# A change to a kernel

A Trainium2 kernel in Tile for eight cores. Each change is traced through the code before it is run; then its result is given, and at the end why.

## The inputs

From the reference program:

~~~python
kernel_name = 'mk_prb_d1_jaxref_r8_17d16a'
~~~

The reference program's inputs, by name, type and shape, before any split over the cores:

~~~text
L0_attn_hidden_states: bfloat16 [2, 2048, 256]
L0_attn_slope_rate: bfloat16 [16, 1, 1]
L0_attn_w_qkv: bfloat16 [6144, 256]
L0_attn_w_gate: bfloat16 [2048, 256]
L0_attn_w_out: bfloat16 [256, 2048]
L0_attn_norm_w: bfloat16 [2048]
L0_ffn_router_w: bfloat16 [256, 64]
L0_ffn_router_bias: bfloat16 [64]
L0_ffn_wg: bfloat16 [64, 256, 64]
L0_ffn_wu: bfloat16 [64, 256, 64]
L0_ffn_wd: bfloat16 [64, 64, 256]
L0_ffn_swg: bfloat16 [2, 256, 256]
L0_ffn_swu: bfloat16 [2, 256, 256]
L0_ffn_swd: bfloat16 [2, 256, 256]
~~~

## The kernel

This version passes the check below.

~~~python
from concourse import mybir, bass, masks
BF = mybir.dt.bfloat16
F32 = mybir.dt.float32
F16 = mybir.dt.float16
U16 = mybir.dt.uint16
U32 = mybir.dt.uint32
I32 = mybir.dt.int32
ACTF = mybir.ActivationFunctionType
ALU = mybir.AluOpType
AX = mybir.AxisListType
ALL = ("core_a", "core_b", "hbm")
GROUP = [list(range(8))]
def input_shard_spec():
    return {
        "L0_attn_hidden_states": ("core_a", None, None),
        "L0_attn_slope_rate": (ALL, None, None),
        "L0_attn_w_qkv": (ALL, None),
        "L0_attn_w_gate": (ALL, None),
        "L0_attn_w_out": (None, ALL),
        "L0_attn_norm_w": (ALL,),
    }
NX = 32
NXS = 8
NB = 64 + NX
def kernel(tc, ins, outs):
    nc = tc.nc
    i_ = {k[3:]: v for k, v in ins.items()}
    out = outs[0][:, :, :]
    SYNC = mybir.DependencyInfo(mybir.DependencyClass.Sync, mybir.DependencyReason.DATA)
    with tc.sbuf_pool(name="const", bufs=1) as cp, \
         tc.sbuf_pool(name="work", bufs=2) as wp, \
         tc.tile_pool(name="dram", bufs=1, space=bass.MemoryType.DRAM) as dp, \
         tc.psum_pool(name="psA", bufs=5) as pp, \
         tc.psum_pool(name="psM", bufs=3) as pm:
        def B(dt=F32, shape=(128, 512)):
            return pp.tile(list(shape), dt, name="B", tag="B")
        def M(dt=F32, shape=(128, 512)):
            return pm.tile(list(shape), dt, name="M", tag="M")
        wgu = cp.tile([128, 2, 64, 2, 64], BF, name="wgu")
        wd = cp.tile([128, 32, 256], BF, name="wd")
        wgx = cp.tile([128, 2, NXS, 2, 64], BF, name="wgx")
        wdx = cp.tile([128, NXS // 2, 256], BF, name="wdx")
        x_sb = cp.tile([128, 4, 256], BF, name="x_sb")
        xv = i_["attn_hidden_states"][0, :, :].rearrange("(s k p) d -> k p s d", k=4, p=128)
        pid = nc.sync.partition_id()
        kq = nc.sync.snap(pid % 4)
        nc.sync.dma_start(out=x_sb[:, 0], in_=xv[bass.ds(kq, 1), :, 0].rearrange("k p d -> p (k d)"))
        nc.sync.dma_start(out=x_sb[:, 1:4], in_=xv[bass.ds(kq, 1), :, 1:4].rearrange("k p s d -> p (k s) d"))
        sl_l = cp.tile([128, 2], BF, name="sl_l")
        nc.scalar.dma_start(out=sl_l[:], in_=i_["attn_slope_rate"][:, :, :].rearrange("a b c -> (a b c)").partition_broadcast(128))
        wqkv_l = wp.tile([128, 6, 256], BF, name="wqkv_l", tag="recv")
        nc.sync.dma_start(out=wqkv_l[:], in_=i_["attn_w_qkv"][:, :].rearrange("(j p) f -> p j f", p=128))
        wgo_l = wp.tile([128, 4, 256], BF, name="wgo_l", tag="recv")
        wga_l, wo_l = wgo_l[:, 0:2], wgo_l[:, 2:4]
        nc.sync.dma_start(out=wga_l, in_=i_["attn_w_gate"][:, :].rearrange("(j p) f -> p j f", p=128))
        nw_l = cp.tile([128, 2], BF, name="nw_l")
        nc.scalar.dma_start(out=nw_l[:], in_=i_["attn_norm_w"][:].rearrange("(h p) -> p h", p=128))
        nc.sync.dma_start(out=wo_l, in_=i_["attn_w_out"][:, :].rearrange("(j p) f -> p j f", p=128))
        rw_l = cp.tile([128, 2, 64], BF, name="rw_l")
        nc.sync.dma_start(out=rw_l[:], in_=i_["ffn_router_w"][:, :].rearrange("(p c) e -> p c e", c=2))
        rb_l = cp.tile([128, 64], BF, name="rb_l")
        nc.sync.dma_start(out=rb_l[:], in_=i_["ffn_router_bias"][:].partition_broadcast(128))
        swgu = wp.tile([128, 2, 2, 2, 256], BF, name="swgu", tag="every")
        swd = wp.tile([128, 4, 256], BF, name="swd", tag="every")
        xn = wp.tile([128, 4, 256], F32, name="xn", tag="part", bufs=1)
        xnb = wp.tile([128, 4, 256], BF, name="xnb", tag="qk0")
        xnT = cp.tile([128, 2, 512], BF, name="xnT")
        xnI = cp.tile([128, 512, 2], BF, name="xnI")
        xlo = wp.tile([128, 4, 256], F16, name="xlo", tag="qk1")
        xloT = wp.tile([128, 2, 512], F16, name="xloT", tag="v_sb")
        xall0 = cp.tile([128, 8, 2, 128], BF, name="xall0")
        xall1 = cp.tile([128, 8, 2, 384], BF, name="xall1")
        mv = cp.tile([128, 4, 2], F32, name="mv")
        rs = cp.tile([128, 4], F32, name="rs")
        send1 = cp.tile([128, 2, 384], BF, name="send1")
        send0 = cp.tile([128, 2, 128], BF, name="send0")
        def ln_stats(t):
            st = wp.tile([128, 6], F32, name="st", bufs=4)
            nc.vector.bn_stats(out=st[:], in_=x_sb[:, t, :])
            nc.vector.bn_aggr(out=mv[:, t, :], in_=st[:])
        def ln_rstd(ta, n):
            nc.vector.tensor_scalar(out=rs[:, ta], in0=mv[:, ta, 1], scalar1=1e-5, scalar2=None, op0=ALU.add)
            nc.gpsimd.tensor_tensor(out=rs[:, ta], in0=rs[:, ta], in1=mhalf[:, 0:n], op=ALU.pow)
        def ln_norm(t, o, eng):
            eng.tensor_scalar(out=o[:, t, :], in0=x_sb[:, t, :], scalar1=mv[:, t, 0:1], scalar2=rs[:, t:t + 1],
                              op0=ALU.subtract, op1=ALU.mult)
        def ln_send(tt, sd, xa):
            xp = B(BF, (128, 2, len(tt) * 128))
            for c in range(2):
                for j, t in enumerate(tt):
                    nc.tensor.transpose(xp[:, c, j * 128:(j + 1) * 128], xnb[:, t, c:256:2], identb[:])
            nc.vector.tensor_copy(out=sd[:], in_=xp[:])
            with tc.collective(replica_groups=GROUP, shared_outs=[xa[:]], sems=1, stream="in%d" % tt[0]) as cc:
                cc.remote_dma_broadcast_einops(xa[:], sd[:], remote_sem=cc.sems[0], repeat="R p c t -> S p R c t")
                trig = cc.last_trigger
                cc.wait_inc(cc.sems[0], 16, acquire=[xa[:]])
            return trig
        wqkT = cp.tile([128, 2, 2, 2, 128], BF, name="wqkT")
        wvT = cp.tile([128, 2, 2, 128], BF, name="wvT")
        wgaT = cp.tile([128, 2, 2, 128], BF, name="wgaT")
        woT = cp.tile([128, 2, 256], BF, name="woT")
        def weights_qkv(h):
            w1 = B(BF, (128, 6, 128))
            for j in range(3):
                for c in range(2):
                    nc.tensor.transpose(w1[:, j * 2 + c, :], wqkv_l[:, h * 3 + j, c:256:2], identb[:])
            w1v = w1[:].rearrange("p (j c) o -> p j c o", j=3)
            nc.scalar.copy(out=wqkT[:, h], in_=w1v[:, 0:2])
            nc.scalar.copy(out=wvT[:, :, h], in_=w1v[:, 2])
        def weights_gate_out():
            w2 = B(BF, (128, 8, 128))
            for h in range(2):
                for c in range(2):
                    nc.tensor.transpose(w2[:, h * 2 + c, :], wga_l[:, h, c:256:2], identb[:])
                    nc.tensor.transpose(w2[:, 4 + h * 2 + c, :], wo_l[:, c, h * 128:(h + 1) * 128], identb[:])
            nc.scalar.copy(out=wgaT[:].rearrange("p h c o -> p (h c) o"), in_=w2[:, 0:4])
            for h in range(2):
                nc.scalar.activation(out=woT[:, h, :].rearrange("p (c o) -> p c o", c=2), in_=w2[:, 4 + 2 * h:6 + 2 * h],
                                     func=ACTF.Copy, scale=nw[:, h:h + 1])
        mhalf = cp.tile([128, 4], F32, name="mhalf")
        identb = cp.tile([128, 128], BF, name="identb")
        identh = cp.tile([128, 128], F16, name="identh")
        ones = cp.tile([128, 128], BF, name="ones")
        nsl = cp.tile([128, 2], F32, name="nsl")
        nw = cp.tile([128, 2], F32, name="nw")
        idx_ij = cp.tile([128, 128], F32, name="idx_ij")
        idx_i1 = cp.tile([128, 128], F32, name="idx_i1")
        idx_k = cp.tile([128, 1], F32, name="idx_k")
        dmask = cp.tile([128, 2, 128], BF, name="dmask")
        qdec = cp.tile([128, 2, 128], BF, name="qdec")
        kdec = cp.tile([128, 2], F32, name="kdec")
        lam = cp.tile([128, 2], F32, name="lam")
        warm = cp.tile([128, 2], F32, name="warm")
        ET = mybir.EngineType
        with tc.high_priority(), tc.manual_schedule(engines={ET.DVE, ET.Pool, ET.PE, ET.Activation}):
            wm0 = wp.tile([128, 512], BF, name="wm0", tag="sg")
            nc.vector.memset(wm0[:], 0.0)
            nc.vector.memset(mhalf[:], -0.5)
            masks.make_identity(nc, identb[:])
            nc.gpsimd.iota(idx_k[:], pattern=[[0, 1]], base=127, channel_multiplier=-1, allow_small_or_imprecise_dtypes=True)
            nc.gpsimd.iota(idx_i1[:], pattern=[[1, 128]], base=1, channel_multiplier=0, allow_small_or_imprecise_dtypes=True)
            nc.gpsimd.iota(idx_ij[:], pattern=[[1, 128]], base=0, channel_multiplier=-1, allow_small_or_imprecise_dtypes=True)
            nc.gpsimd.tensor_scalar(out=idx_ij[:], in0=idx_ij[:], scalar1=0.0, scalar2=None, op0=ALU.max)
            nc.vector.memset(ones[:], 1.0)
            nc.vector.tensor_scalar(out=nsl[:], in0=sl_l[:], scalar1=-1.0, scalar2=None, op0=ALU.mult)
            nc.scalar.activation(out=lam[:], in_=nsl[:], func=ACTF.Exp, scale=128.0)
            for h in range(2):
                nc.scalar.activation(out=kdec[:, h:h + 1], in_=idx_k[:], func=ACTF.Exp, scale=nsl[:, h:h + 1])
                nc.scalar.activation(out=qdec[:, h, :], in_=idx_i1[:], func=ACTF.Exp, scale=nsl[:, h:h + 1])
            for h in range(2):
                nc.scalar.activation(out=dmask[:, h, :], in_=idx_ij[:], func=ACTF.Exp, scale=nsl[:, h:h + 1])
            nc.scalar.activation(out=warm[:], in_=dmask[:, 1, 0:2], func=ACTF.Silu)
            wmp = M()
            def warm_pe(n):
                for i in range(n):
                    nc.tensor.matmul(wmp[:], lhsT=identb[:], rhs=wm0[:], start=True, stop=True)
            warm_pe(9)
            ln_stats(0)
            ln_rstd(slice(0, 1), 1)
            ln_stats(1)
            ln_norm(0, xnb, nc.vector)
            ln_stats(2)
            ln_send([0], send0, xall0)
            weights_qkv(0)
            weights_qkv(1)
            warm_pe(4)
            ln_stats(3)
            ln_rstd(slice(1, 4), 3)
            for h in range(2):
                nc.gpsimd.affine_select(out=dmask[:, h, :], in_=dmask[:, h, :], pattern=[[1, 128]],
                                        compare_op=ALU.is_ge, fill=0.0, base=0, channel_multiplier=-1)
            ln_norm(0, xn, nc.vector)
            nc.vector.tensor_scalar(out=nw[:], in0=nw_l[:], scalar1=0.5, scalar2=None, op0=ALU.mult)
            for t in (1, 2, 3):
                ln_norm(t, xnb, nc.vector)
            trig = ln_send([1, 2, 3], send1, xall1)
            weights_gate_out()
            nc.gpsimd.tensor_copy(out=identh[:], in_=identb[:])
            for t in (1, 2, 3):
                ln_norm(t, xn, nc.vector)
            nc.vector.tensor_tensor(out=xlo[:], in0=xn[:], in1=xnb[:], op=ALU.subtract)
            rb32 = cp.tile([128, 64], F32, name="rb32")
            nc.gpsimd.tensor_copy(out=rb32[:], in_=rb_l[:])
            ut = cp.tile([128, 128], BF, name="ut")
            nc.gpsimd.affine_select(out=ut[:], in_=ones[:], pattern=[[1, 128]], compare_op=ALU.is_gt, fill=0.0,
                                    base=0, channel_multiplier=-1)
            i64 = cp.tile([128, 64], F32, name="i64")
            i64h = cp.tile([128, 64], F16, name="i64h")
            tih = cp.tile([128, 4, 4], F16, name="tih")
            nc.gpsimd.iota(i64[:], pattern=[[1, 64]], base=0, channel_multiplier=0, allow_small_or_imprecise_dtypes=True)
            nc.gpsimd.tensor_copy(out=i64h[:], in_=i64[:])
            inb = cp.tile([128, NB], F16, name="inb")
            nc.gpsimd.iota(inb[:], pattern=[[1, NB]], base=0, channel_multiplier=0, allow_small_or_imprecise_dtypes=True)
            ident8 = cp.tile([64, 4, 8, 16], BF, name="ident8")
            nc.gpsimd.tensor_copy(out=ident8[:], in_=identb[0:64, 0:64].rearrange("p (a b) -> p a b", a=4).unsqueeze(2).to_broadcast([64, 4, 8, 16]))
            tid2 = cp.tile([128, 4], F32, name="tid2")
            nc.gpsimd.iota(tid2[:], pattern=[[256, 4]], base=0, channel_multiplier=2, allow_small_or_imprecise_dtypes=True)
            econ = cp.tile([128, 4, 4], F32, name="econ")
            nc.gpsimd.memset(econ[:], 2.718281828459045)
            hbd = []
            for i in range(3):
                t_ = cp.tile([128, 4, 128], BF, name="hbd%d" % i)
                nc.gpsimd.memset(t_[:], 0.0)
                hbd.append(t_)
        def after_ag(dma):
            tc.add_manual_dep(dma.ins, trig.ins.name, SYNC, reason="bulk loads follow the token exchange")
        def xk(s, r, c):
            return xall0[:, r, c, :] if s == 0 else xall1[:, r, c, (s - 1) * 128:s * 128]
        base = cp.tile([128, 4, 256], F32, name="base")
        fin = cp.tile([128, 4, 256], BF, name="fin")
        y_d = dp.tile([NB * 64, 256], BF, name="y_d")
        state = [None, None]
        stb = [None, None]
        vs = {}
        U = {}
        def stage_a(s, h):
            u = U[s, h] = {}
            qk = []
            for j in range(2):
                t_ = wp.tile([128, 2, 512], BF, name="qk%d" % j)
                for b in range(2):
                    p = B(F32, (128, 4, 128))
                    for c in range(2):
                        nc.tensor.matmul(p[:], lhsT=wqkT[:, h, j, c, :], rhs=xk(s, slice(4 * b, 4 * b + 4), c), start=c == 0, stop=c == 1)
                    nc.scalar.activation(out=t_[:, b], in_=p[:].rearrange("p k i -> p (k i)"), func=ACTF.Silu)
                qk.append(t_)
            u["q"], u["k"] = qk
            if h == 0:
                v_sb = vs[s] = wp.tile([128, 2, 4, 2, 128], BF, name="v_sb", tag="v_sb")
                for b in range(2):
                    for k2 in range(2):
                        vp = B(F32, (128, 2, 256))
                        for k in range(2):
                            for c in range(2):
                                nc.tensor.matmul(vp[:, k, :], lhsT=xk(s, 4 * b + k2 * 2 + k, c),
                                                 rhs=wvT[:, c].rearrange("p h o -> p (h o)"), start=c == 0, stop=c == 1)
                        nc.scalar.activation(out=v_sb[:, b, 2 * k2:2 * k2 + 2].rearrange("p k h e -> p k (h e)"), in_=vp[:], func=ACTF.Silu)
            qd = u["qd"] = wp.tile([128, 8, 128], BF, name="qd")
            (nc.gpsimd if s < 2 else nc.vector).tensor_tensor(out=qd[:], in0=u["q"][:].rearrange("p b (k i) -> p (b k) i", i=128),
                                    in1=qdec[:, h:h + 1, :].to_broadcast([128, 8, 128]), op=ALU.mult)
            th = u["th"] = wp.tile([128, 2, 512], BF, name="th")
            for b in range(2):
                gp = B(F32, (128, 4, 128))
                for c in range(2):
                    nc.tensor.matmul(gp[:], lhsT=wgaT[:, h, c, :], rhs=xk(s, slice(4 * b, 4 * b + 4), c), start=c == 0, stop=c == 1)
                nc.scalar.activation(out=th[:, b], in_=gp[:].rearrange("p k i -> p (k i)"), func=ACTF.Tanh, scale=0.5)
        def late(s, h):
            return M if 2 * s + h >= 5 else B
        def stage_b(s, h):
            u = U[s, h]
            q, k_, v_sb = u["q"], u["k"], vs[s]
            kt = late(s, h)(BF, (128, 8, 128))
            for m in range(8):
                nc.tensor.transpose(kt[:, m, :], k_[:, m // 4, (m % 4) * 128:(m % 4 + 1) * 128], identb[:])
            kd = wp.tile([128, 8, 128], BF, name="kd")
            if s == 0 or (s, h) == (1, 0):
                nc.scalar.activation(out=kd[:], in_=kt[:], func=ACTF.Copy, scale=kdec[:, h:h + 1])
            else:
                nc.vector.tensor_scalar(out=kd[:], in0=kt[:], scalar1=kdec[:, h:h + 1], scalar2=None, op0=ALU.mult)
            smk = u["smk"] = wp.tile([128, 2, 4, 128], BF, name="smk")
            for b in range(2):
                sp = late(s, h)(F32, (128, 4, 128))
                for k in range(4):
                    sl = slice(k * 128, (k + 1) * 128)
                    nc.tensor.matmul(sp[:, k], lhsT=k_[:, b, sl], rhs=q[:, b, sl], start=True, stop=True)
                nc.vector.tensor_tensor(out=smk[:, b], in0=sp[:], in1=dmask[:, h:h + 1, :].to_broadcast([128, 4, 128]), op=ALU.mult)
            Ps = []
            for k2 in range(2):
                P = late(s, h)(F32, (128, 2, 2, 128))
                for k in range(2):
                    for b in range(2):
                        kk = 2 * k2 + k
                        u["last"] = nc.tensor.matmul(P[:, k, b], lhsT=kd[:, b * 4 + kk, :], rhs=v_sb[:, b, kk, h, :], start=True, stop=True)
                Ps.append(P)
            u["st"] = []
            for k in range(4):
                u["st"].append(stb[h])
                if s == 3 and k == 3:
                    continue
                Pk = Ps[k // 2][:, k % 2]
                st_n = wp.tile([128, 2, 128], F32, name="st%d" % h, bufs=2)
                if state[h] is None:
                    nc.vector.tensor_copy(out=st_n[:], in_=Pk)
                else:
                    nc.vector.scalar_tensor_tensor(out=st_n[:], in0=state[h][:], scalar=lam[:, h:h + 1], in1=Pk,
                                                   op0=ALU.mult, op1=ALU.add)
                sb_n = wp.tile([128, 2, 128], BF, name="sb%d" % h, bufs=5)
                nc.scalar.copy(out=sb_n[:], in_=st_n[:])
                state[h], stb[h] = st_n, sb_n
        def stage_c(s, h):
            u = U[s, h]
            v_sb, smk, qd = vs[s], u["smk"], u["qd"]
            if s == 3:
                o, w = fw[h]
                if h == 0:
                    U[s, "part"] = wp.tile([128, 2064], BF, name="part", bufs=1)
                part = U[s, "part"][:, o:o + 8 * w].rearrange("p (S f) -> p S f", S=8)[:, :, 0:128]
            else:
                if h == 0:
                    U[s, "part"] = wp.tile([128, 8, 258], BF, name="part", bufs=1)
                part = U[s, "part"][:, :, h * 128:(h + 1) * 128]
            sq = u["sq"] = wp.tile([128, 2, 512], BF, name="sq")
            for b in range(2):
                op = late(s, h)()
                for k in range(4):
                    sl = slice(k * 128, (k + 1) * 128)
                    st_k = u["st"][k]
                    nc.tensor.matmul(op[:, sl], lhsT=v_sb[:, b, k, h, :], rhs=smk[:, b, k], start=True, stop=st_k is None)
                    if st_k is not None:
                        nc.tensor.matmul(op[:, sl], lhsT=st_k[:, b, :], rhs=qd[:, b * 4 + k, :], start=False, stop=True)
                nc.scalar.activation(out=sq[:, b], in_=op[:], func=ACTF.Square)
                nc.vector.scalar_tensor_tensor(out=part[:, 4 * b:4 * b + 4], in0=u["th"][:, b].rearrange("p (k i) -> p k i", k=4), scalar=1.0,
                                               in1=op[:].rearrange("p (k i) -> p k i", k=4), op0=ALU.add, op1=ALU.mult)
        def stage_d(s):
            part = U[s, "part"]
            ss = B(F32, (128, 8))
            for m in range(8):
                sl = slice((m % 4) * 128, (m % 4 + 1) * 128)
                for h in range(2):
                    nc.tensor.matmul(ss[:, m:m + 1], lhsT=U[s, h]["sq"][:, m // 4, sl], rhs=ones[:, 0:1], start=h == 0, stop=h == 1)
            nc.vector.tensor_copy(out=part[:, :, 256], in_=ss[:])
            nc.vector.tensor_tensor(out=part[:, :, 257], in0=ss[:], in1=part[:, :, 256], op=ALU.subtract)
            recv = U[s, "recv"] = wp.tile([128, 8, 258], BF, name="recv")
            with tc.collective(replica_groups=GROUP, shared_outs=[recv[:]], sems=1, stream="a2a%d" % s) as cc:
                cc.remote_dma_broadcast_einops(recv[:], part[:], remote_sem=cc.sems[0], rearrange="R p S f -> S p R f")
                cc.wait_inc(cc.sems[0], 16, acquire=[recv[:]])
        def rsqrt(x):
            yi = wp.tile([128, 1], I32, name="yi")
            t = wp.tile([128, 1], F32, name="yt")
            y = wp.tile([128, 1], F32, name="y")
            nc.vector.tensor_single_scalar(out=yi[:], in_=x[:].bitcast(I32), scalar=1, op=ALU.logical_shift_right)
            nc.vector.tensor_scalar(out=y[:].bitcast(I32), in0=yi[:], scalar1=-1.0, scalar2=1597463007.0, op0=ALU.mult, op1=ALU.add)
            for _ in range(3):
                nc.vector.tensor_scalar(out=t[:], in0=y[:], scalar1=y[:], scalar2=x[:], op0=ALU.mult, op1=ALU.mult)
                nc.vector.tensor_scalar(out=t[:], in0=t[:], scalar1=-0.5, scalar2=1.5, op0=ALU.mult, op1=ALU.add)
                nc.vector.tensor_tensor(out=y[:], in0=y[:], in1=t[:], op=ALU.mult)
            return y
        def reduce(s):
            recv = U[s, "recv"]
            ssum = wp.tile([128, 1], F32, name="ssum")
            nc.vector.reduce_sum(out=ssum[:], in_=recv[:, :, 256:258], axis=AX.XY)
            nc.vector.tensor_scalar(out=ssum[:], in0=ssum[:], scalar1=1.0 / 2048, scalar2=1e-6, op0=ALU.mult, op1=ALU.add)
            if s < 2:
                ssum = rsqrt(ssum)
            else:
                nc.gpsimd.tensor_tensor(out=ssum[:], in0=ssum[:], in1=mhalf[:, 0:1], op=ALU.pow)
            ap = B(F32, (128, 256))
            for r in range(8):
                for h in range(2):
                    nc.tensor.matmul(ap[:], lhsT=recv[:, r, h * 128:(h + 1) * 128], rhs=woA[:, r, h, :], start=r + h == 0, stop=r + h == 8)
            nc.vector.scalar_tensor_tensor(out=base[:, s], in0=ap[:], scalar=ssum[:], in1=base[:, s],
                                           op0=ALU.mult, op1=ALU.add)
        def publish(s):
            every = wp.tile([128, 8, 256], BF, name="every", tag="v_sb" if s == 2 else "every")
            with tc.collective(replica_groups=GROUP, shared_outs=[every[:]], sems=1, stream="out%d" % s) as cc:
                cc.remote_dma_broadcast_einops(every[:], fin[:, s], remote_sem=cc.sems[0], repeat="R p f -> S p R f")
                cc.wait_inc(cc.sems[0], 16, acquire=[every[:]])
            ov = out.rearrange("b (s k p) d -> s p b k d", s=4, p=128)
            for b in range(2):
                nc.sync.dma_start(out=ov[s, :, b], in_=every[:, 4 * b:4 * b + 4])
        fw = ((0, 128), (1024, 130))
        def last_send(h):
            s = 3
            if h == 0:
                U[s, "recv"] = wp.tile([128, 2064], BF, name="recv")
            o, w = fw[h]
            pv, rv = (U[s, n][:, o:o + 8 * w].rearrange("p (S f) -> p S f", S=8) for n in ("part", "recv"))
            if h == 1:
                ss = B(F32, (128, 8))
                for m in range(8):
                    sl = slice((m % 4) * 128, (m % 4 + 1) * 128)
                    for i in range(2):
                        nc.tensor.matmul(ss[:, m:m + 1], lhsT=U[s, i]["sq"][:, m // 4, sl], rhs=ones[:, 0:1], start=i == 0, stop=i == 1)
                nc.vector.tensor_copy(out=pv[:, :, 128], in_=ss[:])
                nc.vector.tensor_tensor(out=pv[:, :, 129], in0=ss[:], in1=pv[:, :, 128], op=ALU.subtract)
            with tc.collective(replica_groups=GROUP, shared_outs=[rv], sems=1, stream="last%d" % h) as cc:
                cc.remote_dma_broadcast_einops(rv, pv, remote_sem=cc.sems[0], rearrange="R p S f -> S p R f")
                cc.wait_inc(cc.sems[0], 16, acquire=[rv])
        def last_reduce_publish():
            s = 3
            rv = [U[s, "recv"][:, o:o + 8 * w].rearrange("p (S f) -> p S f", S=8) for o, w in fw]
            ssum = wp.tile([128, 1], F32, name="ssum")
            every = wp.tile([128, 8, 2, 128], BF, name="every", tag="every")
            ov = out.rearrange("b (s k p) d -> s p b k d", s=4, p=128)
            ap = [B(F32, (128, 128)) for f in range(2)]
            for f in range(2):
                for r in range(8):
                    nc.tensor.matmul(ap[f][:], lhsT=rv[0][:, r, :], rhs=woA[:, r, 0, f * 128:(f + 1) * 128], start=r == 0, stop=False)
            wm = M()
            for i in range(8):
                nc.tensor.matmul(wm[:], lhsT=identb[:], rhs=xnT[:, 0, :], start=True, stop=True)
            nc.vector.reduce_sum(out=ssum[:], in_=rv[1][:, :, 128:130], axis=AX.XY)
            nc.vector.tensor_scalar(out=ssum[:], in0=ssum[:], scalar1=1.0 / 2048, scalar2=1e-6, op0=ALU.mult, op1=ALU.add)
            nc.gpsimd.tensor_tensor(out=ssum[:], in0=ssum[:], in1=mhalf[:, 0:1], op=ALU.pow)
            for f in range(2):
                fs = slice(f * 128, (f + 1) * 128)
                for r in range(8):
                    nc.tensor.matmul(ap[f][:], lhsT=rv[1][:, r, 0:128], rhs=woA[:, r, 1, fs], start=False, stop=r == 7)
                fo = cp.tile([128, 128], BF, name="fo%d" % f)
                nc.vector.scalar_tensor_tensor(out=fo[:], in0=ap[f][:], scalar=ssum[:], in1=base[:, s, fs], op0=ALU.mult, op1=ALU.add)
                with tc.collective(replica_groups=GROUP, shared_outs=[every[:, :, f]], sems=1, stream="lastout%d" % f) as cc:
                    cc.remote_dma_broadcast_einops(every[:, :, f], fo[:], remote_sem=cc.sems[0], repeat="R p f -> S p R f")
                    cc.wait_inc(cc.sems[0], 16, acquire=[every[:, :, f]])
            for b in range(2):
                eng = nc.sync if b == 0 else nc.scalar
                eng.dma_start(out=ov[s, :, b], in_=every[:, 4 * b:4 * b + 4].rearrange("p k f d -> p k (f d)"))
        stage_a(0, 0)
        woA = cp.tile([128, 8, 2, 256], BF, name="woA")
        with tc.collective(replica_groups=GROUP, shared_outs=[woA[:]], sems=1, stream="wo") as cc:
            cc.remote_dma_broadcast_einops(woA[:], woT[:], remote_sem=cc.sems[0], repeat="R p h f -> S p R h f")
            cc.wait_inc(cc.sems[0], 16, acquire=[woA[:]])
        after_ag(nc.sync.dma_start(out=swgu[:, 0], in_=i_["ffn_swg"][:, :, :].rearrange("s (p c) h -> p s c h", c=2)))
        after_ag(nc.sync.dma_start(out=swgu[:, 1], in_=i_["ffn_swu"][:, :, :].rearrange("s (p c) h -> p s c h", c=2)))
        after_ag(nc.sync.dma_start(out=swd[:], in_=i_["ffn_swd"][:, :, :].rearrange("s (j p) d -> p (s j) d", p=128)))
        with tc.high_priority():
            xq = B(F16, (128, 2, 512))
            for c in range(2):
                for t in range(4):
                    nc.tensor.transpose(xq[:, c, t * 128:(t + 1) * 128], xlo[:, t, c:256:2], identh[:])
            nc.vector.tensor_copy(out=xloT[:], in_=xq[:])
            nc.gpsimd.tensor_copy(out=xnI[:, 0:128].rearrange("p t c -> p c t"), in_=send0[:])
            nc.gpsimd.tensor_copy(out=xnI[:, 128:512].rearrange("p t c -> p c t"), in_=send1[:])
            nc.gpsimd.tensor_copy(out=xnT[:, :, 0:128], in_=send0[:])
            nc.gpsimd.tensor_copy(out=xnT[:, :, 128:512], in_=send1[:])
            lg = M(F32, (128, 4, 64))
            for t in range(4):
                for c in range(2):
                    hi = send0[:, c, :] if t == 0 else send1[:, c, (t - 1) * 128:t * 128]
                    nc.tensor.matmul(lg[:, t, :], lhsT=hi, rhs=rw_l[:, c, :], start=c == 0, stop=False)
                for c in range(2):
                    nc.tensor.matmul(lg[:, t, :], lhsT=xloT[:, c, t * 128:(t + 1) * 128], rhs=rw_l[:, c, :], start=False, stop=c == 1)
            lgs = cp.tile([128, 4, 64], F32, name="lgs")
            lb = cp.tile([128, 4, 64], F32, name="lb")
            top = cp.tile([128, 4, 8], F32, name="top")
            tix = cp.tile([128, 4, 8], U32, name="tix")
            tif = cp.tile([128, 4, 4], F32, name="tif")
            mx = cp.tile([128, 4], F32, name="mx")
            sm = cp.tile([128, 4], F32, name="sm")
            oh = cp.tile([128, 4, 4, 64], F16, name="oh")
            tmp = wp.tile([128, 4, 4, 64], F32, name="tmp", tag="big", bufs=1)
            ck = cp.tile([128, 4, 4], F32, name="ck")
            slot = cp.tile([128, 4, 4], F32, name="slot")
            mask = cp.tile([128, 4, 64], BF, name="mask")
            BC = [128, 4, 4, 64]
            nc.vector.tensor_tensor(out=lb[:], in0=lg[:], in1=rb32[:].unsqueeze(1).to_broadcast([128, 4, 64]), op=ALU.add)
            nc.scalar.copy(out=lgs[:], in_=lg[:])
            sm2 = cp.tile([128, 4, 2], F32, name="sm2")
            mone = cp.tile([128, 4], F32, name="mone")
            nc.gpsimd.memset(mone[:], -1.0)
            for t in range(4):
                nc.vector.max(out=top[:, t, :], in_=lb[:, t, :])
                nc.vector.max_index(out=tix[:, t, :], in_max=top[:, t, :], in_values=lb[:, t, :])
            nc.vector.tensor_copy(out=tih[:], in_=tix[:, :, 0:4])
            nc.vector.tensor_copy(out=tif[:], in_=tix[:, :, 0:4])
            nc.vector.tensor_tensor(out=oh[:], in0=i64h[:].unsqueeze(1).unsqueeze(1).to_broadcast(BC),
                                    in1=tih[:].unsqueeze(3).to_broadcast(BC), op=ALU.is_equal)
            m2 = wp.tile([128, 4, 2, 64], F16, name="m2", tag="sg")
            nc.vector.tensor_tensor(out=m2[:], in0=oh[:, :, 0:2], in1=oh[:, :, 2:4], op=ALU.add)
            nc.vector.tensor_tensor(out=mask[:], in0=m2[:, :, 0], in1=m2[:, :, 1], op=ALU.add)
            pos = M(F32, (128, 4, 64))
            nc.tensor.matmul(pos[:], lhsT=ut[:], rhs=mask[:], start=True, stop=False)
            for n in (3, 2, 1):
                nc.tensor.matmul(pos[:, 4 - n:4, :], lhsT=ones[:], rhs=mask[:, 0:n, :], start=False, stop=n == 1)
            cnt = M(F32, (128, 1))
            for t in range(4):
                nc.tensor.matmul(cnt[0:64, :], lhsT=mask[:, t, :], rhs=ones[:, 0:1], start=t == 0, stop=t == 3)
            cnti = cp.tile([64, 1], I32, name="cnti")
            ext = cp.tile([64, 1], BF, name="ext")
            nc.vector.tensor_scalar(out=cnti[:], in0=cnt[0:64, :], scalar1=63.0, scalar2=None, op0=ALU.add)
            nc.vector.tensor_single_scalar(out=cnti[:], in_=cnti[:], scalar=6, op=ALU.logical_shift_right)
            nc.vector.tensor_scalar(out=ext[:], in0=cnti[:], scalar1=-1.0, scalar2=0.0, op0=ALU.add, op1=ALU.max)
            extb = cp.tile([64, 128], BF, name="extb")
            nc.vector.tensor_copy(out=extb[:], in_=ext[:].to_broadcast([64, 128]))
            xe = M(F32, (128, 128))
            nc.tensor.matmul(xe[:, 0:65], lhsT=extb[:], rhs=ut[0:64, 0:65], start=True, stop=True)
            nc.tensor.matmul(xe[0:64, 66:67], lhsT=ut[0:64, 1:65], rhs=ext[:], start=True, stop=True)
            incl = cp.tile([64, 1], F32, name="incl")
            nc.vector.tensor_copy(out=incl[:], in_=xe[0:64, 66:67])
            own = cp.tile([64, NX], BF, name="own")
            nc.vector.tensor_scalar(out=own[:], in0=i64[0:64, 0:NX], scalar1=incl[:], scalar2=None, op0=ALU.is_ge)
            Ae = cp.tile([128, 64], F32, name="Ae")
            nc.vector.scalar_tensor_tensor(out=Ae[:], in0=xe[:, 0:64], scalar=63.0, in1=i64[:], op0=ALU.add, op1=ALU.subtract)
            xtot = cp.tile([128, 1], I32, name="xtot")
            nc.vector.tensor_copy(out=xtot[:], in_=xe[:, 64:65])
            exps = M(F32, (128, NX))
            nc.tensor.matmul(exps[:], lhsT=ones[0:64, :], rhs=own[:], start=True, stop=True)
            exid = cp.tile([128, NX], I32, name="exid")
            nc.vector.tensor_scalar(out=exid[:], in0=exps[:], scalar1=63.0, scalar2=None, op0=ALU.min)
            t1 = wp.tile([128, 4, 64], F32, name="t1", tag="sg")
            nc.vector.scalar_tensor_tensor(out=t1[:], in0=pos[:], scalar=64.0, in1=Ae[:].unsqueeze(1).to_broadcast([128, 4, 64]),
                                           op0=ALU.is_ge, op1=ALU.mult)
            nc.vector.scalar_tensor_tensor(out=t1[:], in0=t1[:], scalar=64.0, in1=pos[:], op0=ALU.mult, op1=ALU.add)
            nc.gpsimd.tensor_tensor(out=tmp[:], in0=oh[:], in1=t1[:].unsqueeze(2).to_broadcast(BC), op=ALU.mult)
            nc.vector.reduce_sum(out=slot[:], in_=tmp[:], axis=AX.X)
            nc.vector.scalar_tensor_tensor(out=slot[:], in0=tif[:], scalar=64.0, in1=slot[:], op0=ALU.mult, op1=ALU.add)
            sloti = cp.tile([128, 4, 4], U32, name="sloti")
            rowi = cp.tile([128, 4, 4], U32, name="rowi")
            coli = cp.tile([128, 4, 4], U32, name="coli")
            rowf = cp.tile([128, 4, 4], F16, name="rowf")
            colf = cp.tile([128, 4, 4], F16, name="colf")
            nc.vector.tensor_copy(out=sloti[:], in_=slot[:])
            nc.vector.tensor_single_scalar(out=rowi[:], in_=sloti[:], scalar=63, op=ALU.bitwise_and)
            nc.vector.tensor_copy(out=rowf[:], in_=rowi[:])
            nc.vector.tensor_single_scalar(out=coli[:], in_=sloti[:], scalar=6, op=ALU.logical_shift_right)
            nc.vector.tensor_copy(out=colf[:], in_=coli[:])
            tib = M(F32, (128, NB))
            oa = wp.tile([128, 16, 64], F16, name="oa", bufs=1)
            oat = wp.tile([128, 16, 64], F16, name="oat", bufs=1)
            ob = wp.tile([128, 16, NB], F16, name="ob", tag="big", bufs=1)
            rowv, colv = (v[:].rearrange("p t k -> p (t k)").unsqueeze(2) for v in (rowf, colf))
            nc.vector.tensor_tensor(out=oa[:], in0=i64h[:].unsqueeze(1).to_broadcast([128, 16, 64]),
                                    in1=rowv.to_broadcast([128, 16, 64]), op=ALU.is_equal)
            for t in range(4):
                nc.scalar.activation(out=oat[:, 4 * t:4 * t + 4], in_=oa[:, 4 * t:4 * t + 4], func=ACTF.Copy, scale=tid2[:, t:t + 1])
            for q in range(4):
                qs = slice(4 * q, 4 * q + 4)
                nc.vector.tensor_tensor(out=ob[:, qs], in0=inb[:].unsqueeze(1).to_broadcast([128, 4, NB]),
                                        in1=colv[:, qs].to_broadcast([128, 4, NB]), op=ALU.is_equal)
                for k in range(4 * q, 4 * q + 4):
                    nc.tensor.matmul(tib[0:64, :], lhsT=oat[:, k], rhs=ob[:, k], start=k == 0, stop=k == 15)
            tis = cp.tile([64, NB], F16, name="tis")
            nc.vector.tensor_copy(out=tis[:], in_=tib[0:64, :])
            ixp = M(F32, (128, NB, 4))
            for r in range(4):
                nc.tensor.matmul(ixp[:, :, r], lhsT=ident8[:, r], rhs=tis[:], start=True, stop=True)
            ixs = cp.tile([128, NB * 4], U16, name="ixs")
            nc.vector.tensor_copy(out=ixs[:], in_=ixp[:].rearrange("p a b -> p (a b)"))
        dg = [None]
        def router_weights():
            tw = wp.tile([128, 4, 4, 64], F32, name="tw", tag="big", bufs=1)
            first = nc.vector.reduce_max(out=mx[:], in_=lgs[:], axis=AX.X)
            tc.add_manual_dep(first.ins, ic[6].ins.name, SYNC, reason="not before the first groups are under way")
            nc.vector.tensor_tensor(out=lgs[:], in0=lgs[:], in1=mx[:].unsqueeze(2).to_broadcast([128, 4, 64]), op=ALU.subtract)
            nc.vector.tensor_tensor(out=tw[:], in0=oh[:], in1=lgs[:].unsqueeze(2).to_broadcast(BC), op=ALU.mult)
            nc.vector.reduce_sum(out=ck[:], in_=tw[:], axis=AX.X)
            nc.gpsimd.tensor_tensor(out=ck[:], in0=econ[:], in1=ck[:], op=ALU.pow)
            nc.gpsimd.tensor_tensor(out=sm2[:], in0=ck[:, :, 0:2], in1=ck[:, :, 2:4], op=ALU.add)
            nc.gpsimd.tensor_tensor(out=sm[:], in0=sm2[:, :, 0], in1=sm2[:, :, 1], op=ALU.add)
            nc.gpsimd.tensor_tensor(out=sm[:], in0=sm[:], in1=mone[:], op=ALU.pow)
            ckh = cp.tile([128, 4, 4], F16, name="ckh")
            nc.gpsimd.tensor_tensor(out=ckh[:], in0=ck[:], in1=sm[:].unsqueeze(2).to_broadcast([128, 4, 4]), op=ALU.mult)
            dg[0] = wp.tile([128, 4, 4, 128], F16, name="dg", tag="big", bufs=1)
            for t in range(4):
                nc.gpsimd.tensor_tensor(out=dg[0][:, t], in0=identb[:].unsqueeze(1).to_broadcast([128, 4, 128]),
                                        in1=ckh[:, t].unsqueeze(2).to_broadcast([128, 4, 128]), op=ALU.mult)
        for g in range(8):
            e = slice(8 * g, 8 * g + 8)
            for j, n in enumerate(("ffn_wg", "ffn_wu")):
                for c in range(2):
                    after_ag(nc.sync.dma_start(out=wgu[:, c, e, j, :], in_=i_[n][e, c::2, :].rearrange("e p f -> p e f")))
            after_ag(nc.sync.dma_start(out=wd[:, 4 * g:4 * g + 4], in_=i_["ffn_wd"][e, :, :].rearrange("(i e) f d -> (e f) i d", e=2)))
        def load_extra(x0):
            _, es = nc.values_load_multi_w_load_instructions(exid[0:1, x0:x0 + NXS], engines=[ET.SP], min_val=0, max_val=63)
            for x, e in enumerate(es):
                for j, n in enumerate(("ffn_wg", "ffn_wu")):
                    nc.sync.dma_start(out=wgx[:, :, x, j, :], in_=i_[n][bass.ds(e, 1)].rearrange("o (p c) f -> p (o c) f", c=2))
                nc.sync.dma_start(out=wdx[64 * (x % 2):64 * (x % 2) + 64, x // 2, :], in_=i_["ffn_wd"][bass.ds(e, 1)].rearrange("o f d -> (o f) d"))
        shh = []
        def shared_up(ch):
            gu = []
            for w_ in (swgu[:, 0], swgu[:, 1]):
                ps = M()
                for c in range(2):
                    nc.tensor.matmul(ps[:], lhsT=w_[:, ch // 2, c, (ch % 2) * 128:(ch % 2 + 1) * 128], rhs=xnT[:, c, :],
                                     start=c == 0, stop=c == 1)
                gu.append(ps)
            sg = wp.tile([128, 512], BF, name="sg")
            nc.scalar.activation(out=sg[:], in_=gu[0][:], func=ACTF.Silu)
            if ch % 2 == 0:
                shh.append(wp.tile([128, 2, 512], BF, name="hh", tag="yg"))
            nc.vector.tensor_tensor(out=shh[ch // 2][:, ch % 2], in0=gu[1][:], in1=sg[:], op=ALU.mult)
        def shared_down(j):
            sacc = M(F32, (128, 2, 256))
            for i in range(2):
                t = 2 * j + i
                for ch in range(4):
                    nc.tensor.matmul(sacc[:, i, :], lhsT=shh[ch // 2][:, ch % 2, t * 128:(t + 1) * 128], rhs=swd[:, ch, :], start=ch == 0, stop=ch == 3)
            nc.vector.tensor_tensor(out=base[:, 2 * j:2 * j + 2], in0=sacc[:], in1=x_sb[:, 2 * j:2 * j + 2], op=ALU.add)
        ic = []
        def moe_up(g, x0=0):
            if True:
                xg = wp.tile([128, 512, 2], BF, name="xg", bufs=3)
                ic.append(nc.gpsimd.indirect_copy(out=xg[:], data=xnI[:], idxs=ixs[:, g * 32:(g + 1) * 32], i_know_this_is_slow=True))
                gp = M(F32, (128, 8, 64))
                for j in range(8):
                    for c in range(2):
                        lw = wgu[:, c, 8 * g + j] if g < 8 else wgx[:, c, 8 * (g - 8) + j - x0]
                        nc.tensor.matmul(gp[:, j], lhsT=lw.rearrange("p j f -> p (j f)"), rhs=xg[:, j * 64:(j + 1) * 64, c], start=c == 0, stop=c == 1)
                sg = wp.tile([64, 8, 64], BF, name="rsg")
                nc.scalar.activation(out=sg[:], in_=gp[0:64], func=ACTF.Silu)
                hb = hbd[g % 3]
                for e2 in range(2):
                    r = slice(64 * e2, 64 * e2 + 64)
                    nc.vector.tensor_tensor(out=hb[r, :, r], in0=gp[64:128, e2:8:2, :], in1=sg[:, e2:8:2, :], op=ALU.mult)
                hbs[g] = hb
        def moe_down(g, x0=0):
            if True:
                hb = hbs[g]
                ysb = wp.tile([128, 4, 256], BF, name="ysb", bufs=3)
                for i in range(2):
                    yp = M(F32, (128, 2, 256))
                    for j in range(2):
                        rw = wd[:, 4 * g + 2 * i + j, :] if g < 8 else wdx[:, 4 * (g - 8) + 2 * i + j - x0 // 2, :]
                        nc.tensor.matmul(yp[:, j], lhsT=hb[:, 2 * i + j, :], rhs=rw, start=True, stop=True)
                    if i == 0:
                        nc.scalar.copy(out=ysb[:, 0:2], in_=yp[:])
                    else:
                        nc.vector.tensor_copy(out=ysb[:, 2:4], in_=yp[:])
                nc.sync.dma_start(out=y_d[g * 512:(g + 1) * 512, :].rearrange("(i p) d -> p i d", p=128), in_=ysb[:])
        hbs = {}
        def moe_group(g, x0=0):
            moe_up(g, x0)
            moe_down(g, x0)
        def moe_rest():
            flag = nc.values_load(xtot[0:1, :], min_val=0, max_val=NX)
            with tc.If(flag > NXS):
                load_extra(NXS)
                moe_group(9, NXS)
                with tc.If(flag > 2 * NXS):
                    for x in range(2 * NXS, NX, 8):
                        load_extra(x)
                        moe_group(8 + x // 8, x)
        ygs = {}
        def moe_gather(t):
            yg = ygs[t] = wp.tile([128, 4, 256], BF, name="yg") if t < 2 else wp.tile([128, 4, 256], BF, name="yg", tag="xg", bufs=3)
            for k in range(4):
                nc.gpsimd.indirect_dma_start(out=yg[:, k, :], out_offset=None, in_=y_d[:, :],
                                             in_offset=bass.IndirectOffsetOnAxis(sloti[:, t, k:k + 1], 0),
                                             bounds_check=NB * 64 - 1, oob_is_err=False)
        def moe_combine(t, after):
            cb = M(F32, (128, 256))
            with tc.issue_after(U[after]["last"].ins):
                for k in range(4):
                    nc.tensor.matmul(cb[:], lhsT=dg[0][:, t, k], rhs=ygs[t][:, k, :], start=k == 0, stop=k == 3)
            nc.vector.tensor_tensor(out=fin[:, t] if t < 3 else base[:, t], in0=cb[:], in1=base[:, t], op=ALU.add)
        units = [(s, h) for s in range(4) for h in range(2)]
        fill = {0: [lambda: shared_up(0), lambda: shared_up(1), lambda: shared_up(2), lambda: shared_up(3)],
                1: [lambda: load_extra(0), lambda: moe_up(0), lambda: moe_up(1), lambda: moe_down(0)],
                2: [lambda: shared_down(0), lambda: shared_down(1), lambda: moe_up(2), lambda: moe_down(1), lambda: moe_up(3), lambda: moe_down(2), lambda: moe_up(4), lambda: moe_down(3), lambda: moe_up(5), lambda: moe_down(4)],
                3: [lambda: reduce(0), lambda: moe_up(6), lambda: moe_down(5), lambda: moe_up(7), lambda: moe_down(6), router_weights, lambda: moe_up(8), lambda: moe_down(7), lambda: moe_down(8), moe_rest],
                4: [lambda t=t: moe_gather(t) for t in range(4)],
                5: [],
                6: [lambda: reduce(1)] + [lambda t=t: moe_combine(t, (3, 0)) for t in range(2)] + [lambda t=t: publish(t) for t in range(2)] +
                   [lambda: reduce(2), lambda: moe_combine(2, (3, 0)), lambda: publish(2)],
                7: [lambda: moe_combine(3, (3, 1))]}
        for i, (s, h) in enumerate(units):
            stage_b(s, h)
            if i < 7:
                stage_a(*units[i + 1])
            for f in fill[i]:
                f()
            stage_c(s, h)
            if h == 1:
                stage_d(s) if s < 3 else last_send(1)
            elif s == 3:
                last_send(0)
        last_reduce_publish()
~~~

## The check

Each version is built for the chip and then run in the instruction-level simulator with its race detector on. The run must end, and the outputs must be finite and agree with the reference within bounds. A version can fail by a data race, a semaphore race, a deadlock, NaN or inf, wrong values, a read of memory that it has not written, or a refusal by the build. The simulator fills memory that was never written with NaN and refuses most reads of bytes that still belong to an earlier tile. Tile gives a tile its slot at its first write; tiles of one tag take their slots in the order in which the code first writes them, while other ready work may be reordered; a deadlock over slots is found when the kernel is built.

## Change 1, to the kernel above

~~~diff
--- before.py
+++ after.py
@@ -253,7 +253,7 @@
             for m in range(8):
                 nc.tensor.transpose(kt[:, m, :], k_[:, m // 4, (m % 4) * 128:(m % 4 + 1) * 128], identb[:])
             kd = wp.tile([128, 8, 128], BF, name="kd")
-            if s == 0 or (s, h) == (1, 0):
+            if s == 0 or (s, h) in ((1, 0), (3, 1)):
                 nc.scalar.activation(out=kd[:], in_=kt[:], func=ACTF.Copy, scale=kdec[:, h:h + 1])
             else:
                 nc.vector.tensor_scalar(out=kd[:], in0=kt[:], scalar1=kdec[:, h:h + 1], scalar2=None, op0=ALU.mult)
@@ -371,8 +371,7 @@
                     sl = slice((m % 4) * 128, (m % 4 + 1) * 128)
                     for i in range(2):
                         nc.tensor.matmul(ss[:, m:m + 1], lhsT=U[s, i]["sq"][:, m // 4, sl], rhs=ones[:, 0:1], start=i == 0, stop=i == 1)
-                nc.vector.tensor_copy(out=pv[:, :, 128], in_=ss[:])
-                nc.vector.tensor_tensor(out=pv[:, :, 129], in0=ss[:], in1=pv[:, :, 128], op=ALU.subtract)
+                nc.scalar.copy(out=pv[:, :, 128:130].bitcast(F32), in_=ss[:].unsqueeze(2))
             with tc.collective(replica_groups=GROUP, shared_outs=[rv], sems=1, stream="last%d" % h) as cc:
                 cc.remote_dma_broadcast_einops(rv, pv, remote_sem=cc.sems[0], rearrange="R p S f -> S p R f")
                 cc.wait_inc(cc.sems[0], 16, acquire=[rv])
@@ -389,7 +388,7 @@
             wm = M()
             for i in range(8):
                 nc.tensor.matmul(wm[:], lhsT=identb[:], rhs=xnT[:, 0, :], start=True, stop=True)
-            nc.vector.reduce_sum(out=ssum[:], in_=rv[1][:, :, 128:130], axis=AX.XY)
+            nc.vector.reduce_sum(out=ssum[:], in_=rv[1][:, :, 128:130].bitcast(F32), axis=AX.XY)
             nc.vector.tensor_scalar(out=ssum[:], in0=ssum[:], scalar1=1.0 / 2048, scalar2=1e-6, op0=ALU.mult, op1=ALU.add)
             nc.gpsimd.tensor_tensor(out=ssum[:], in0=ssum[:], in1=mhalf[:, 0:1], op=ALU.pow)
             for f in range(2):
~~~

### Trace

1. The hunks in diff order.
   - Hunk 1, `stage_b`: for (3,1), `kd` (tag `kd`, [128,8,128] BF) is written by ScalarE from `kt` with `scale=kdec[:, 1:2]`, no longer by VectorE.
   - Hunk 2, `last_send(1)`: two VectorE writes of `pv` columns 128 and 129 become one ScalarE copy of `ss` (PSUM, [128,8] F32) into `pv[:, :, 128:130].bitcast(F32)`.
   - Hunk 3, `last_reduce_publish`: the `reduce_sum` reads `rv[1][:, :, 128:130]` as F32. Semaphores, tags and tile shapes stay.

2. Hunk 1 operands. `kt` comes from `late(3,1)`: 2*3+1 = 7 >= 5, so M. Its size is 8*128*2 = 2048 bytes, one bank. ScalarE may read PSUM in any dtype and writes SBUF here. The form is the one that runs at (0,0), (0,1) and (1,0). `kdec` is F32 [128,2], filled for both h by the Exp loop at the start. The value is the same product `kt*kdec`, rounded to BF.

3. Can moving `kd` to ScalarE close a cycle? It needs only the eight transposes and a `kd` slot. Of the two `kd` slots, (3,1) takes the one used by (2,1), whose readers are the P matmuls of (2,1), long before it. The ScalarE work ahead of it (sq and `sb` of earlier units, `th` of (3,1)) waits on nothing produced from this `kd`. The P matmuls follow it. No cycle.

4. Geometry of the F32 view. `fw[1]` is (1024, 130), so the slice is 1024 to 1024+8*130 = 2064, exactly the tile width. For S=0 the pair starts at element 1152, byte 2304 = 4*576. For S=1 it is 1282, byte 2564 = 4*641. For S=7 it is 1152+910 = 2062, byte 4124 = 4*1031, ending at byte 4128, the row's end. The S step is 130 BF = 260 bytes = 65 F32. The last dim has step 1 and count 2, so it folds into one F32. SBUF tiles are padded to 32-byte units, so the start is aligned; the Trainium skill's SBUF page asks only for a multiple of the element size.

5. Are the shapes equal? Out is [128,8,1]; `ss[:].unsqueeze(2)` is [128,8,1]. Both are F32, so there is no cast. The rewritten view covers all 4 bytes per S that the two old writes covered. The `part` loop in `stage_c` writes only `[:, :, 0:128]`, so no byte pair overlaps.

6. Does the builder take a size-changing `bitcast`? `rsqrt` bitcasts F32 to I32 of equal width only. The widening code is not printed; by the layout in step 4 the view is representable. This stays a residual risk.

7. Order around the send. Before: ss matmuls, VectorE copy, VectorE subtract, send. Now: ss matmuls, ScalarE copy, send. Tile tracks the copy's read of `ss` and its write of `part`. The send reads all of `pv`, which includes those bytes, so it waits for the copy and for `stage_c`'s writes. The neighbours on ScalarE are the Square activations of (3,1), which feed the same ss matmuls through `sq`; no reverse wait exists. `ss` has a B bank to itself, so VectorE elsewhere meets a different bank.

8. Does the transfer keep the bits? `remote_dma_broadcast_einops(rv, pv, ...)` has BF on both sides, hence no dtype cast; it is a byte move. `rv` has the same offsets in `recv` (tag slot of 2064 BF elements), so bytes 2304.. come back as the same F32 words, one set per sender r.

9. Could the low halves matter as BF values? A low half with exponent bits all ones looks like a BF NaN: about 1 in 256, so of 8*128*8 = 8192 words some thirty would. Who reads them as BF? The matmuls read `rv[1][:, r, 0:128]`, columns 0 to 127 only. The sole reader of 128:130 is the `reduce_sum` in F32. Only the send touches them as BF, and it does no arithmetic. Whether the simulator inspects a plain transfer for NaN patterns is not shown; the danger is real but rests on unseen behaviour.

10. The reduction. [128,8,1] F32 over XY adds eight partial sums into F32 `ssum`; formerly it added hi and lo halves of the same sums. The new value is at least as exact. Output and input are F32, so there is no low-precision accumulation. `acquire=[rv]` covers the read bytes, and the wait of 16 stands as before. The `pow` on GpSimd reads SBUF only.

11. Weighing. `stage_d` and `reduce(s)` for s < 3 keep the hi/lo pair at 256:258, untouched and matched with each other; sender and receiver of the last exchange change together. The riskiest new access is the F32 word stored in BF columns 128:130. It is closed by byte offset 2304 with a 260-byte step, and by `rv[1][:, r, 0:128]` keeping the matmuls off it. What remains is a NaN check on the transfer (E) or a refusal of the bitcast (H). The forecast is a pass.

Verdict before the run: it passes the check (chance of passing: 69 in 100).

### Result

The version produced NaN or inf.

~~~text
concourse.bass_interp.WorkerFailure: Worker process crashed during simulation: 2 (exit code 1), 3 (exit code 1), 4 (exit code 1), 7 (exit code 1)
Worker 2 raised bass_rust.NonfiniteError: part_2454 has 1 nan elements, 0.006009615384615385%
(The other workers' errors are in this exception's `raised`, and on stderr.)
~~~

## Trying a fix

Step 9 found it: one NaN at 0.006009615384615385% is 1 in 16640 = 128*130, likely one 130-column `pv` slice of `part_2454` read as BF by the send, where a low half of `ss` sits in column 128. The send must carry `pv` and `rv` as F32.

~~~diff
--- before.py
+++ after.py
@@ -373,4 +373,5 @@
                         nc.tensor.matmul(ss[:, m:m + 1], lhsT=U[s, i]["sq"][:, m // 4, sl], rhs=ones[:, 0:1], start=i == 0, stop=i == 1)
                 nc.scalar.copy(out=pv[:, :, 128:130].bitcast(F32), in_=ss[:].unsqueeze(2))
+                pv, rv = pv.bitcast(F32), rv.bitcast(F32)
             with tc.collective(replica_groups=GROUP, shared_outs=[rv], sems=1, stream="last%d" % h) as cc:
                 cc.remote_dma_broadcast_einops(rv, pv, remote_sem=cc.sems[0], rearrange="R p S f -> S p R f")
~~~

Each row of 130 BF becomes 65 F32 words. The last word is the finite sum; in the other 64 the upper half is a finite BF value, so none can be NaN. Start byte 2048 and step 260 divide by 4, and bytes, counts and slots stay. The new risk is a collective or its tracking refusing widened views in `shared_outs` or `acquire`. The copy built with such a view, so a pass is likely. Chance of passing: 81 in 100.

The patched version passed the check.

The pass confirms that the widened views build and that the F32 send meets no NaN; no chip ran it. It only quiets the check: the same bytes go to the same places in the same order, and nothing of the change is given up. "The send must carry `pv` and `rv` as F32" is too strong: finite BF high and remainder columns, as `stage_d` writes them, would also serve.

## Why change 1 failed

The deciding rule is that the finiteness test takes elements in the dtype of the view through which an instruction reads them, a plain transfer included. The failing message's element count points to this rule, and the run with the F32 view agrees. Before the change, these two columns held a rounded BF value and its BF remainder, both finite.

On a chip only the checker objects: the send has BF on both sides and so no cast, a plain DMA is described as a memory copy, and the matmuls read only `rv[1][:, r, 0:128]`.

The trace in hindsight. Step 9 held the cause and left it undecided. It then called the danger one of "unseen behaviour". The check lists NaN or inf as a failure of its own, beside wrong values, but beyond the outputs does not say where it tests for them. The printed call passed `pv`, a BF view with no `bitcast`, so a test on the transfer would see BF elements.

Step 11 named the right access as the riskiest and closed it with byte offset 2304 and the matmul slice. Those settle alignment and later readers, while the send stood open. Of its two leftover risks, the NaN check on the transfer (E) is the one that occurred. The refusal of the bitcast (H) did not: the build gave a program that ran. What failed was the claim that the access was closed, and with it the forecast of a pass.

Step 8's byte move holds for the data but says nothing about the test. Step 4's geometry holds as well, and it is what lets the whole row of 130 BF be sent as 65 F32 words. The `kd` change in steps 2 and 3 remains in the patched version, together with the F32 copy and the F32 sum.

To carry over. When F32 words are packed into a BF tile through `bitcast`, check the dtype of every later read, transfers included. A send through the BF view exposes the low halves to the finiteness test, even where no arithmetic uses them.
